# Four-layer graph neural network over 3125 nodes and 50000 edges

A Trainium2 kernel in raw Bass, and a series of changes to it. Each change is traced through the code, then its result is given.

The kernel ranks the edges into slots sorted by node, then runs its layers as stages, each a set of engine queues in its own `nc.Block()`. `sum_stage`, `attention_stage` and `head_stage` walk 416 slot tiles, the last two in groups of four: rows are gathered by DMA, TensorE sums messages through one-hot matmuls into PSUM banks, and VectorE adds each bank into `c.AGG`. Explicit semaphores order the engines, and VectorE also waits for its own results through `c.own` or a stage semaphore. In `attention_stage` the semaphore `s_add` counts the clearing of `c.AGG` as one and then every `add`, which frees the two banks of `b_m`. `output_stage` scales `c.AGG`, adds `b3`, applies an ELU through the double-buffered `low` and stores five chunks of five node tiles.

## The inputs

The reference program's inputs, by name, type and shape:

~~~text
x: float32 [3125, 256]
src: int32 [50000]
dst: int32 [50000]
edge_attr_64: float32 [50000, 64]
edge_type_8: int32 [50000]
edge_weight: float32 [50000]
L0_gnn_W1: float32 [256, 256]
L0_gnn_b1: float32 [256]
L0_gnn_W2: float32 [256, 256]
L0_gnn_b2: float32 [256]
L1_gnn_weight: float32 [8, 256, 256]
L1_gnn_gamma: float32 [256]
L1_gnn_beta: float32 [256]
L2_gnn_ln_g: float32 [256]
L2_gnn_ln_b: float32 [256]
L2_gnn_Wq: float32 [256, 256]
L2_gnn_bq: float32 [256]
L2_gnn_Wk: float32 [256, 256]
L2_gnn_bk: float32 [256]
L2_gnn_Wv: float32 [256, 256]
L2_gnn_bv: float32 [256]
L2_gnn_Wo: float32 [256, 256]
L2_gnn_bo: float32 [256]
L2_gnn_Wdk: float32 [256, 64]
L2_gnn_bdk: float32 [256]
L2_gnn_Wdv: float32 [256, 64]
L2_gnn_bdv: float32 [256]
L3_gnn_W: float32 [256, 64]
L3_gnn_Wl: float32 [4, 64]
L3_gnn_Wr: float32 [4, 64]
L3_gnn_b: float32 [64]
~~~

## The kernel

This version passes the check below. Parts that the changes do not touch are left out, as marked.

~~~python
import numpy as np
import concourse.bass as bass
import concourse.mybir as mybir
from contextlib import ExitStack
P = 128
N_NODES, N_EDGES, D, D_EDGE, N_RELS, HEADS, D_HEAD = 3125, 50000, 256, 64, 8, 4, 64
NODE_TILES = -(-N_NODES // P)
NODE_ROWS = NODE_TILES * P
PAD_NODE = NODE_ROWS - 1
LAST_ROWS = N_NODES - (NODE_TILES - 1) * P
EDGE_COLS = 8 * -(-N_EDGES // (8 * P))
EDGE_ROWS = EDGE_COLS * P
SLOT_TILES = (EDGE_COLS + NODE_TILES - 1) // 8 * 8
SLOTS = SLOT_TILES * P
ROW = D_EDGE + 2
PART_BITS = 10
PART = 1 << PART_BITS
AGG_W = D + HEADS
LN_EPS, BN_EPS, SUM_EPS = 1e-5, 1e-5, 1e-12
U = 8
UH = 16
G = 4
Q4 = UH // G
NK = 5
SCATTER_0 = 21
WORK = 12800
# ... lines 27 to 29 left out
ALU = mybir.AluOpType
ACT = mybir.ActivationFunctionType
AXX = mybir.AxisListType.X
assert PAD_NODE * 2 * P + P < PART * PART
assert EDGE_COLS * P + NODE_TILES * (P - 1) < (SLOT_TILES + 1) * P
BIAS = {}
# ... lines 36 to 40 left out
BIAS_W = _at
def wait(eng, sem, value):
    if isinstance(value, int) and value <= 0:
        return
    eng.wait_ge(sem, value)
def at(t, n=1):
    return bass.ds(t, n)
class Chip:
    def __init__(self, nc, ctx):
# ... lines 50 to 84 left out
        self.ix = sb("ix", [P, UH], i32)
        self.EL = sb("EL", [P, NODE_TILES, HEADS], f32)
        self.mv = sb("mv", [P, NODE_TILES, 2], f32)
        self.st = sb("st", [P, NODE_TILES, 6], f32)
# ... lines 89 to 99 left out
    def sb(self, name, shape, dt):
        return self.ctx.enter_context(self.nc.sbuf_tensor(name, shape, dt))
    def ps(self, name, shape, dt):
        return self.ctx.enter_context(self.nc.psum_tensor(name, shape, dt))
    def sem(self, name):
        return self.ctx.enter_context(self.nc.semaphore(name))
    def b(self, name):
        return self.bias[:, BIAS[name][0]:BIAS[name][1]]
# ... lines 108 to 129 left out
class Prep:
    def __init__(self, nc, c, ctx):
        def sb(name, shape, dt=f32):
            return ctx.enter_context(nc.sbuf_tensor(name, shape, dt))
# ... lines 134 to 143 left out
        self.scan3 = self.scan.rearrange("p (b t) -> p b t", b=NODE_TILES)
        agg = c.AGG[:, :, :].rearrange("p a b -> p (a b)")
        cols = [agg[:, k * EDGE_COLS:(k + 1) * EDGE_COLS] for k in range(14)]
        self.src, self.dst, self.typ = (a.bitcast(i32) for a in cols[0:3])
# ... lines 148 to 153 left out
class Ranks:
    def __init__(self, nc, c, prep, n, key, nt, banks):
        self.nc, self.c, self.prep, self.n, self.key, self.nt, self.banks = nc, c, prep, n, key, nt, banks
    def tensor(self, pe):
        nc, c, r = self.nc, self.c, self.prep
        below, all_, ends, tiles = self.banks
        B = NODE_TILES
# ... lines 161 to 168 left out
    def vector(self, v):
        nc, c, r, V = self.nc, self.c, self.prep, self.nc.vector
        below, all_, ends, tiles = self.banks
        B = NODE_TILES
        small = r.small
        cum, cnt, used, end, off, one_end = (small[:, j, 0:B] for j in range(6))
        def own(ins):
            v.wait_ge(c.own.sem, c.own(ins))
# ... lines 177 to 209 left out
def rank_stage(nc, c, src, dst, typ, wgt, att_rows, prep):
# ... lines 211 to 216 left out
    with nc.Block() as block:
        @block.sync
        def _(sp):
            for into, a in ((prep.w_in, wgt), (prep.dst, dst), (prep.src, src), (prep.typ, typ)):
                sp.dma_start(into, a[:, :]).then_inc(s_key, 16)
            sp.wait_ge(s_zero, 1)
            dest = att_rows.rearrange("(p r) c -> p (r c)", p=P)
            fills = SLOT_TILES // ztiles
            for k in range(fills):
                sp.dma_start(dest[:, k * ztiles * ROW:(k + 1) * ztiles * ROW], zeros).then_inc(s_fill, 16)
            sp.wait_ge(s_fill, 16 * fills)
# ... lines 228 to 230 left out
            def own(ins):
                n[0] += 1
                ins.then_inc(s_cst, 1)
                p.wait_ge(s_cst, n[0])
# ... lines 235 to 261 left out
        def _(act):
            act.wait_ge(s_turn, 1)
            act.wait_ge(s_const, 1)
            nc.scalar.activation(tF[2], tF[0], ACT.Sin, bias=c.eps[:, 1:2],
                                 scale=-2.0 * float(np.pi)).then_inc(s_sin, 1)
        @block.tensor
        def _(pe):
            pe.wait_ge(s_const, 12)
            ranks.tensor(pe)
        @block.vector
        def _(v):
            def own(ins):
                v.wait_ge(c.own.sem, c.own(ins))
            V = nc.vector
# ... lines 276 to 281 left out
            own(V.tensor_scalar(tF[1], tF[0], -1.0, 1.0, ALU.mult, ALU.add))
            V.tensor_tensor(tF[0], tF[0], tF[1], ALU.min).then_inc(s_turn, 1)
            own(V.tensor_scalar(tF[3], prep.w_in, 5.0, 0.5, ALU.is_lt, ALU.mult))
            v.wait_ge(s_sin, 1)
# ... lines 286 to 301 left out
class Scatter:
    UP, HP = 14, 7
    STEPS = EDGE_COLS // 14
    def __init__(self, nc, c, prep, attr, att_rows, rows, s_row, first, last):
        self.nc, self.c, self.prep, self.attr, self.att_rows, self.rows = nc, c, prep, attr, att_rows, rows
        self.s_row, self.first, self.last = s_row, first, last
        assert EDGE_COLS % self.UP == 0
        self.base = [c.rows_base[k] - 16 * first for k in range(self.UP)]
        self.ix_base = c.ix_base - 2 * first
        for k in range(self.UP):
            c.rows_base[k] += 16 * (last - first)
        c.ix_base += 2 * (last - first)
    def half(self, it, h):
        return range(self.HP * h, self.HP * h + self.HP), at(it * self.UP + self.HP * h, self.HP)
    def landed(self, eng, it, buffers):
        for k in buffers:
            eng.wait_ge(self.c.s_rows[k], it * 16 + self.base[k])
    def loop(self, eng, half):
        for h in range(2):
            half(self.first, h, True)
        with eng.Fori(self.first + 1, self.last) as it:
            for h in range(2):
                half(it, h, False)
    def sync(self, sp):
        def load(it, h, first):
            ks, cols = self.half(it, h)
            if not first:
                self.landed(sp, it, ks)
            sp.dma_start(self.rows[:, ks[0]:ks[-1] + 1, 0:D_EDGE], self.attr[:, cols, :]).then_inc(self.s_row[h], 16)
        self.loop(sp, load)
    def gpsimd(self, p):
        c, prep = self.c, self.prep
        def scatter(it, h, first):
            ks, cols = self.half(it, h)
            if not first:
                self.landed(p, it, ks)
            self.nc.gpsimd.tensor_copy(c.ix[:, ks[0]:ks[-1] + 1], prep.slot_d[:, cols])
            self.nc.gpsimd.tensor_copy(self.rows[:, ks[0]:ks[-1] + 1, D_EDGE:ROW],
                                       prep.carry[:, cols, :]).then_inc(c.s_ix, 1)
            p.wait_ge(self.s_row[h], it * 16 + 16)
            p.wait_ge(c.s_ix, it * 2 + (h + 1 + self.ix_base))
            p.sem_inc(c.s_go, 1)
# ... lines 344 to 348 left out
def edge_stage(nc, c, attr, x, weights, att_rows, table, prep, s_row, last):
# ... lines 350 to 364 left out
    with nc.Block() as block:
        @block.sync
        def _(sp):
            scatter.sync(sp)
        @block.gpsimd
        def _(p):
            scatter.gpsimd(p)
# ... lines 372 to 393 left out
        def _(act):
            for into, a in loads:
                act.dma_start(into, a).then_inc(s_load, 16)
            def scaled(it, first):
                for s in range(S4):
                    t = it * S4 + s
                    act.wait_ge(s_oh, t + 1)
                    if not first:
                        act.wait_ge(s_acc, t - S4 + 1)
                    for j in range(2):
                        if not by_vector(s, j):
                            ins = nc.scalar.activation(lo1[:, s, j, :], lo[:, s, :], ACT.Copy,
                                                       scale=prep.part[:, j, at(t)])
                    ins.then_inc(s_lo, 1)
            scaled(0, True)
            with act.Fori(1, EDGE_COLS // S4) as it:
                scaled(it, False)
            act.wait_ge(s_load, 16 * len(loads))
            layer.scalar(act)
        @block.vector
        def _(v):
            V = nc.vector
            def own(ins):
                v.wait_ge(c.own.sem, c.own(ins))
# ... lines 418 to 472 left out
        def own(ins):
            v.wait_ge(c.own.sem, c.own(ins))
# ... lines 475 to 493 left out
class GroupNorm:
    STEPS = 8
# ... lines 496 to 508 left out
    def variance(self, v, g):
        V = self.nc.vector
# ... lines 511 to 523 left out
    def scales(self, v, g):
        V = self.nc.vector
# ... lines 526 to 556 left out
class Product:
    TURNS = (0, 1, 0, 1, 7)
# ... lines 559 to 601 left out
    def take(self, eng, name, it, i, k):
        for q, (_, n, who, f) in enumerate(self.chunks):
            if who == name:
                eng.wait_ge(self.s_mm[q], i + 1)
                f(eng, it, i, k, self.c.bank[self.banks[q][k]][:, 0:n]).then_inc(self.s_ev[q], 1)
    def ahead(self, eng, name, begin, n, between=None):
        for i in range(n):
            begin(0, i, i)
# ... lines 610 to 618 left out
    def scalar(self, act, make, before=None, between=None):
        def begin(g, i, k):
            if before and k == 0:
                before(g)
            wait(act, self.s_tp, i - NK + 1)
            make(i, self.h[:, k, :]).then_inc(self.s_h, 1)
        self.ahead(act, "act", begin, 2, between)
    def vector(self, v, between=None):
        def begin(g, i, k):
            v.wait_ge(self.s_tp, i + 1)
            self.nc.vector.tensor_copy(self.hT[:, k, :, :].rearrange("p a b -> p (a b)"),
                                       self.c.bank[self.TURNS[k]][:, 0:2 * P]).then_inc(self.s_ht, 1)
# ... lines 631 to 636 left out
class Store:
# ... lines 638 to 641 left out
    def free(self, eng, it, k):
        wait(eng, self.s[k], it * 16 + self.base)
    def sync(self, sp):
        with sp.Fori(0, NODE_TILES // NK) as it:
            for k in range(NK):
                self.put(sp, it * NK + k, k)
        self.landed(sp)
# ... lines 649 to 655 left out
class LayerZero:
# ... lines 657 to 664 left out
    def keep_x(self, v, it, i, k, ps):
        V, x = self.nc.vector, self.c.X[:, at(i), :]
        V.tensor_tensor(x, ps.unsqueeze(1), x, ALU.add).then_inc(self.s_x, 1)
        v.wait_ge(self.s_x, i + 1)
        return V.tensor_tensor(x, x, self.b12.unsqueeze(1), ALU.add)
# ... lines 670 to 674 left out
    def vector(self, v):
        self.nc.vector.tensor_tensor(self.b12, self.c.b("b1"), self.c.b("b2"), ALU.add).then_inc(self.s_b, 1)
        self.norm.vector(v, self.c.X)
        v.wait_ge(self.s_b, 1)
        self.prod.vector(v)
    def scalar(self, act):
# ... lines 681 to 685 left out
    def tensor(self, pe):
        self.prod.tensor(pe)
def node_stage_1(nc, c, table, prep, attr, att_rows, s_row, first):
# ... lines 689 to 696 left out
    PB = 4
# ... lines 698 to 718 left out
    with nc.Block() as block:
        @block.vector
        def _(v):
            nc.vector.tensor_scalar(cinv[:], c.AGG[:, :, D], 1.0, None, ALU.max).then_inc(s_c, 1)
            v.wait_ge(s_c, 1)
            nc.vector.reciprocal(cinv[:], cinv[:]).then_inc(s_c, 1)
# ... lines 725 to 727 left out
            def own(ins):
                v.wait_ge(c.own.sem, c.own(ins))
            V = nc.vector
# ... lines 731 to 742 left out
        def _(act):
            prod.scalar(act, normed(nc, c, c.X, ACT.Relu), norm.scalar(act))
            store.put(act, NODE_TILES - 1, (NODE_TILES - 1) % NK)
            store.landed(act)
        @block.tensor
        def _(pe):
            prod.tensor(pe)
        @block.sync
        def _(sp):
            scatter.sync(sp)
            scatter.landed(sp, scatter.last, range(Scatter.UP))
            def load(it, k, first):
                if not first:
                    sp.wait_ge(s_pay, it * PB + (k - PB + 1))
                sp.dma_start(att[:, k, :, :], slot_rows[:, at(it * (PB * U) + k * U, U), :]).then_inc(s_at[k], 16)
            for k in range(PB):
                load(0, k, True)
            with sp.Fori(1, SLOT_TILES // (PB * U)) as it:
                for k in range(PB):
                    load(it, k, False)
        @block.gpsimd
        def _(p):
            scatter.gpsimd(p)
            with p.Fori(0, SLOT_TILES // (PB * U)) as it:
                for k in range(PB):
                    p.wait_ge(s_at[k], it * 16 + 16)
                    p.sem_inc(c.s_go, 1)
                    nc.gpsimd.tensor_copy(payload[:, at(it * (PB * U) + k * U, U)],
                                          att[:, k, :, ROW - 1]).then_inc(s_pay, 1)
def batch_norm_stage(nc, c):
# ... lines 773 to 777 left out
    with nc.Block() as block:
        @block.tensor
        def _(pe):
            def column_sums(bank, of, ready=None):
                for g, (i0, i1) in enumerate(chunks):
                    if ready:
                        pe.wait_ge(ready, g + 1)
                    for i in range(i0, i1):
                        ones = c.ones if i < NODE_TILES - 1 else c.ones_last
                        mm = nc.tensor.matmul(bank[:, 0:D], ones[:], of[:, i, 0:D], start=(i == 0),
                                              stop=(i == NODE_TILES - 1))
                mm.then_inc(s_sum, 1)
            column_sums(c.bank[0], c.AGG)
            column_sums(c.bank[1], sq, s_sq)
        @block.scalar
        def _(act):
            act.wait_ge(s_sum, 1)
            nc.scalar.mul(neg_mean, c.bank[0][:, 0:D], -1.0 / N_NODES).then_inc(s_nm, 1)
            for g, (i0, i1) in enumerate(chunks):
                act.wait_ge(s_cen, g + 1)
                nc.scalar.activation(sq[:, i0:i1, :], c.AGG[:, i0:i1, 0:D], ACT.Square).then_inc(s_sq, 1)
            act.wait_ge(s_sum, 2)
            nc.scalar.activation(scale, c.bank[1][:, 0:D], ACT.Sqrt, bias=c.eps[:, 2:3],
                                 scale=1.0 / N_NODES).then_inc(s_std, 1)
        @block.gpsimd
        def _(p):
            nc.gpsimd.tensor_tensor(c.X[:, :, :], c.X[:, :, :],
                                    c.b("beta").unsqueeze(1).broadcast_to([P, NODE_TILES, D]),
                                    ALU.add).then_inc(s_x, 1)
        @block.vector
        def _(v):
            def own(ins):
                v.wait_ge(c.own.sem, c.own(ins))
            def rows(ap):
                return ap.unsqueeze(1).broadcast_to([P, NK, D])
            v.wait_ge(s_nm, 1)
            for i0, i1 in chunks:
                a = c.AGG[:, i0:i1, 0:D]
                nc.vector.tensor_tensor(a, a, rows(neg_mean), ALU.add).then_inc(s_cen, 1)
            v.wait_ge(s_std, 1)
            own(nc.vector.reciprocal(scale, scale))
            own(nc.vector.tensor_tensor(scale, scale, c.b("gamma"), ALU.mult))
            v.wait_ge(s_x, 1)
            scaled = []
            for i0, i1 in chunks:
                a = c.AGG[:, i0:i1, 0:D]
                scaled.append(c.own(nc.vector.tensor_tensor(a, a, rows(scale), ALU.mult)))
            for (i0, i1), done in zip(chunks, scaled):
                v.wait_ge(c.own.sem, done)
                x = c.X[:, i0:i1, :]
                nc.vector.tensor_tensor(x, x, c.AGG[:, i0:i1, 0:D], ALU.add)
def node_stage_2(nc, c, table):
    cv = Carve(c.work)
    out = cv(NK, 2 * D)
    H = c.AGG
# ... lines 833 to 842 left out
    def row(k):
        return q[:, k, :].unsqueeze(1)
    def parts_scalar(act):
        def f(it, k):
# ... lines 847 to 872 left out
    with nc.Block() as block:
        @block.vector
        def _(v):
            norm.vector(v, c.X)
            norm2.vector(v, H, lambda v, i: v.wait_ge(s_h, i + 1))
            parts = parts_vector(v)
            prod.vector(v, parts)
            for k in range(4):
                parts(NODE_TILES // NK, k)
        @block.gpsimd
        def _(p):
            def rows_and_x(it, k):
                i, rows, x = it * NK + k, prod.h[:, k, :], c.X[:, at(it * NK + k), :]
                p.wait_ge(prod.s_h, i + 1)
                nc.gpsimd.tensor_tensor(rows, rows, c.b("ln_g"), ALU.mult).then_inc(s_g, 1)
                nc.gpsimd.tensor_tensor(x, x, H[:, at(i), 0:D], ALU.add).then_inc(s_x, 1)
                p.wait_ge(s_g, i + 1)
                nc.gpsimd.tensor_tensor(rows, rows, c.b("ln_b"), ALU.add).then_inc(s_hn, 1)
                p.wait_ge(s_x, i + 1)
                p.sem_inc(c.s_go, 1)
                nc.gpsimd.tensor_tensor(x, x, c.b("bo").unsqueeze(1), ALU.add)
            with p.Fori(0, NODE_TILES // NK) as it:
                for k in range(NK):
                    rows_and_x(it, k)
        @block.scalar
        def _(act):
            norm.scalar(act)
            norm.ready(act)
            make = normed(nc, c, c.X, ACT.Relu)
            with act.Fori(0, NODE_TILES) as i:
                make(i, flat(H[:, at(i), 0:D])).then_inc(s_h, 1)
            norm2.scalar(act)
            norm2.ready(act)
            parts = parts_scalar(act)
            prod.scalar(act, normed(nc, c, H, ACT.Identity), between=parts)
            for k in range(3):
                parts(NODE_TILES // NK, k)
        @block.tensor
        def _(pe):
            prod.tensor(pe, s_hn)
        @block.sync
        def _(sp):
            store.sync(sp)
class HeadProduct(Product):
    def second(self, pe, i, k):
        wlr, n, _, _ = self.chunks[1]
        pe.wait_ge(self.s_ev[0], i + 1)
        self.bank_free(pe, 1, i, k)
        self.nc.tensor.matmul(self.c.bank[self.banks[1][k]][:, 0:n], self.xT[0:D_HEAD, k, :], wlr, start=True,
                              stop=True).then_inc(self.s_mm[1], 1)
    def products(self, pe, i, k):
        w = self.chunks[0][0]
        self.bank_free(pe, 0, i, k)
        for z in range(2):
            mm = self.nc.tensor.matmul(self.c.bank[self.banks[0][k]][0:D_HEAD, 0:P], w[:, z, :], self.hT[:, k, z, :],
                                       start=(z == 0), stop=(z == 1))
        mm.then_inc(self.s_mm[0], 1)
# ... lines 930 to 946 left out
def node_stage_3(nc, c, table):
    cv = Carve(c.work)
    xT = cv(NK, P)
    out = cv(NK, D_HEAD + 2 * HEADS)
    s_el = c.sem("s_n3_el")
    norm = Norm(nc, c)
    def add_x(v, it, i, k, ps):
        return nc.vector.tensor_tensor(c.X[:, at(i), :], ps.unsqueeze(1), c.X[:, at(i), :], ALU.add)
    def keep_xT(act, it, i, k, ps):
        return nc.scalar.copy(xT[0:D_HEAD, k, :], ps[0:D_HEAD, :])
    def keep_rows(act, it, i, k, ps):
        store.free(act, it, k)
        return nc.scalar.copy(out[:, k, :], ps)
    back = Product(nc, c, "n3o", cv, [(c.wo, D, "dve", add_x)])
    prod = HeadProduct(nc, c, "n3", cv, [(c.w3, P, "act", keep_xT),
                                         (c.wlr[:, :], D_HEAD + 2 * HEADS, "act", keep_rows)])
    prod.xT = xT
    store = Store(c, lambda k: out[:, k, 0:D_T3], table, [prod.s_ev[1], s_el])
    with nc.Block() as block:
        @block.vector
        def _(v):
            def stats_before(it, k):
                i = it * NK + k
                if not (isinstance(i, int) and i == 0):
                    v.wait_ge(back.s_ev[0], i)
                    norm.stats(v, c.X, i - 1)
            back.vector(v, stats_before)
            v.wait_ge(back.s_ev[0], NODE_TILES)
            norm.stats(v, c.X, NODE_TILES - 1)
            norm.vector(v)
            prod.vector(v)
        @block.scalar
        def _(act):
            back.scalar(act, lambda i, o: nc.scalar.copy(o, flat(c.AGG[:, at(i), 0:D])))
            norm.scalar(act)
            norm.ready(act)
            prod.scalar(act, normed(nc, c, c.X, ACT.Relu))
        @block.tensor
        def _(pe):
            back.tensor(pe)
            prod.tensor(pe)
        @block.gpsimd
        def _(p):
            with p.Fori(0, NODE_TILES // NK) as it:
                for k in range(NK):
                    i = it * NK + k
                    p.wait_ge(prod.s_ev[1], i + 1)
                    nc.gpsimd.tensor_copy(c.EL[:, at(i), :], out[:, k, D_T3:D_T3 + HEADS].unsqueeze(1)).then_inc(s_el, 1)
        @block.sync
        def _(sp):
            store.sync(sp)
def output_stage(nc, c, out):
    cv = Carve(c.work)
    CH = NK
    low = cv(2, CH * D)
    rinv = c.sb("rinv", [P, NODE_TILES, HEADS], f32)
    s_low, s_exp, s_y, s_o = c.sem("s_out_low"), c.sem("s_out_exp"), c.sem("s_out_y"), c.sem("s_out_dma")
    s_m, s_b = c.sem("s_out_mean"), c.sem("s_out_bias")
    n_ch = NODE_TILES // CH
    def heads(g):
        return c.AGG[:, g * CH:(g + 1) * CH, 0:D].rearrange("p i (h d) -> p i h d", h=HEADS)
    with nc.Block() as block:
        @block.vector
        def _(v):
            def own(ins):
                v.wait_ge(c.own.sem, c.own(ins))
            V = nc.vector
            own(V.tensor_scalar(rinv[:, :, :], c.AGG[:, :, D:D + HEADS], SUM_EPS, None, ALU.max))
            own(V.reciprocal(rinv[:, :, :], rinv[:, :, :]))
            def begin(g):
                i0, i1 = g * CH, (g + 1) * CH
                yh = heads(g)
                V.tensor_tensor(yh, yh, rinv[:, i0:i1, :].unsqueeze(3).broadcast_to([P, CH, HEADS, D_HEAD]),
                                ALU.mult).then_inc(s_m, 1)
            def middle(g):
                v.wait_ge(s_b, g + 1)
                if g >= 2:
                    v.wait_ge(s_y, g - 1)
                V.tensor_scalar(low[:, g % 2, :].rearrange("p (a b) -> p a b", a=CH),
                                c.AGG[:, g * CH:(g + 1) * CH, 0:D], 0.0, None, ALU.min).then_inc(s_low, 1)
            def end(g):
                y = c.AGG[:, g * CH:(g + 1) * CH, 0:D]
                x = c.X[:, g * CH:(g + 1) * CH, :]
                e = low[:, g % 2, :].rearrange("p (a b) -> p a b", a=CH)
                v.wait_ge(s_exp, g + 1)
                own(V.scalar_tensor_tensor(out=y, in0=y, scalar=0.0, in1=e, op0=ALU.max, op1=ALU.add))
                V.scalar_tensor_tensor(out=x, in0=y, scalar=-1.0, in1=x, op0=ALU.add, op1=ALU.add).then_inc(s_y, 1)
            begin(0)
            begin(1)
            middle(0)
            for g in range(n_ch):
                if g + 2 < n_ch:
                    begin(g + 2)
                if g + 1 < n_ch:
                    middle(g + 1)
                end(g)
        @block.gpsimd
        def _(p):
            for g in range(n_ch):
                p.wait_ge(s_m, g + 1)
                nc.gpsimd.tensor_tensor(heads(g), heads(g), c.b("b3").unsqueeze(1).unsqueeze(1).broadcast_to(
                    [P, CH, HEADS, D_HEAD]), ALU.add).then_inc(s_b, 1)
        @block.scalar
        def _(act):
            for g in range(n_ch):
                act.wait_ge(s_low, g + 1)
                nc.scalar.activation(low[:, g % 2, :], low[:, g % 2, :], ACT.Exp).then_inc(s_exp, 1)
        @block.sync
        def _(sp):
            for g in range(n_ch):
                sp.wait_ge(s_y, g + 1)
                full = CH if g < n_ch - 1 else CH - 1
                r0 = g * CH * P
                sp.dma_start(out[r0:r0 + full * P, :].rearrange("(i p) d -> p i d", p=P),
                             c.X[:, g * CH:g * CH + full, :]).then_inc(s_o, 16)
            sp.dma_start(out[(NODE_TILES - 1) * P:N_NODES, :], c.X[0:LAST_ROWS, NODE_TILES - 1, :]).then_inc(s_o, 16)
            sp.wait_ge(s_o, 16 * (n_ch + 1))
class Gather:
    def __init__(self, nc, c, idx, table, rows, n=U):
        self.nc, self.c, self.idx, self.table, self.rows, self.n = nc, c, idx, table, rows, n
# ... lines 1067 to 1093 left out
def edge_loop(eng, body, n=U):
    last = SLOT_TILES // n - 1
    body(0, True, False)
    with eng.Fori(1, last) as it:
        body(it, False, False)
    body(last, False, True)
# ... lines 1100 to 1110 left out
def sum_stage(nc, c, name, idx, lo, nt, table, counted):
    W = D + 1 if counted else D
    cv = Carve(c.work)
    rows, onehot = cv(U, W), cv(U, P)
    s_0, s_oh, s_mm, s_add = c.sem(f"s_{name}_zero"), c.sem(f"s_{name}_oh"), c.sem(f"s_{name}_mm"), c.sem(f"s_{name}_add")
    gather = Gather(nc, c, idx, table, lambda k: rows[:, k, 0:D])
    with nc.Block() as block:
        @block.gpsimd
        def _(p):
            gather.gpsimd(p, s_mm)
        @block.scalar
        def _(act):
            gather.copy_indices(act, 0, 0)
            gather.copy_indices(act, 0, 1)
            with act.Fori(1, SLOT_TILES // U) as it:
                for h in range(2):
                    gather.copy_indices(act, it, h)
        @block.tensor
        def _(pe):
            pe.wait_ge(s_0, 2)
            def body(it, first, last):
                for k in range(U):
                    t = it * U + k
                    gather.landed(pe, it, k)
                    pe.wait_ge(s_oh, t + 1)
                    wait(pe, s_add, t - G + 1)
                    nc.tensor.matmul(c.bank[k % G][:, 0:W], onehot[:, k, :], rows[:, k, :], start=True,
                                     stop=True).then_inc(s_mm, 1)
            edge_loop(pe, body)
        @block.vector
        def _(v):
            V = nc.vector
            if counted:
                V.memset(rows[:, :, D:W], 1.0).then_inc(s_0, 1)
            else:
                v.sem_inc(s_0, 1)
            V.memset(c.AGG[:, :, :], 0.0).then_inc(s_0, 1)
            regs = [v.alloc_register(f"{name}_nt{k}") for k in range(U)]
            def build(t, k):
                V.tensor_scalar(onehot[:, k, :], c.iota_f[:], lo[:, at(t)], None, ALU.is_equal).then_inc(s_oh, 1)
# ... lines 1151 to 1153 left out
            def body(it, first, last):
                v.load(regs, nt[0:1, at(it * U, U)])
                for k in range(U):
# ... lines 1157 to 1159 left out
                    if not (last and k + G >= U):
                        build(t + G, (k + G) % U)
                    wait(v, s_add, t)
                    sums = c.AGG[:, at(node_tile), 0:W]
                    V.tensor_tensor(sums, c.bank[k % G][:, 0:W].unsqueeze(1), sums, ALU.add).then_inc(s_add, 1)
            edge_loop(v, body)
def attention_stage(nc, c, table, att_rows):
    cv = Carve(c.work)
    kv = c.wrel[:, :, :].rearrange("p a (b c) -> p (a b) c", c=2 * D)
    assert 2 * N_RELS * D == U * 2 * D
    dkv = cv(G, 2 * D)
    prod, scratch = cv(2, D), cv(D)
    msg = cv(U, D)
    att = cv(UH, ROW)
    attT, nodeT = cv(2, G, P), cv(2, G, P, dt=bf16)
    onehot = cv(UH, P, dt=bf16)
    weighted = cv(G, P)
    dot, act_dot, weight = cv(UH), cv(UH), cv(UH)
    assert cv.n <= Q3_AT
    s_att = [c.sem(f"s_l2_att{q}") for q in range(Q4)]
    (s_0, s_oh, s_tr, s_cp, s_dk, s_q, s_si, s_t1, s_dot, s_msg, s_msg_v, s_sd, s_w, s_wo, s_mm, s_add) = (
        c.sem(f"s_l2_{n}") for n in ("zero", "oh", "tr", "cp", "dk", "q", "si", "t1", "dot", "msg", "msg_v", "sd", "w",
                                     "wo", "mm", "add"))
    gather = Gather(nc, c, c.idx_d2, table, lambda k: kv[:, k, :])
    b_oT = c.bank[0][:, 0:G * P // 2].bitcast(bf16).rearrange("p (a b) -> p a b", a=G)
    b_aT, b_d, b_q, b_m = c.bank[1], (c.bank[2], c.bank[3]), (c.bank[4], c.bank[5]), (c.bank[6], c.bank[7])
    def loop_steps(eng, step):
        def body(it, first, last):
            for q in range(Q4):
                step(it, q)
        edge_loop(eng, body, UH)
    def steps(eng, step):
        step(0, -1)
        loop_steps(eng, step)
    def message_made(eng, g, j):
        if j == G - 1:
            wait(eng, s_msg_v, g + 1)
        else:
            wait(eng, s_msg, g * (G - 1) + (j + 1))
    with nc.Block() as block:
        @block.gpsimd
        def _(p):
            def message(it8, k, gathers):
                t, g, j = it8 * U + k, it8 * (U // G) + k // G, k % G
                if j < G - 1:
                    gather.landed(p, it8, k)
                    p.wait_ge(s_si, t + 1)
                    wait(p, s_mm, t - U + 1)
                    nc.gpsimd.tensor_tensor(msg[:, k, :], kv[:, k, D:2 * D], dkv[:, j, D:2 * D],
                                            ALU.mult).then_inc(s_msg, 1)
                if gathers:
                    if k % G == 0:
                        p.wait_ge(gather.s_ix, it8 * (U // G) + (gather.ix_base + U // G + k // G + 1))
                    p.wait_ge(s_t1, t + 1)
                    message_made(p, g, j)
                    p.sem_inc(gather.s_go, 1)
                    gather.issue(p, k)
# ... lines 1217 to 1226 left out
            for k in range(U):
                message(last, k, False)
        @block.sync
        def _(sp):
            def load(it, q):
                g = it * Q4 + q
                wait(sp, s_w, g - Q4 + 1)
                sp.dma_start(att[:, G * q:G * q + G, :],
                             att_rows[:, at(g * G, G), :]).then_inc(s_att[q], 16)
            for q in range(Q4):
                load(0, q)
            with sp.Fori(1, SLOT_TILES // UH) as it:
                for q in range(Q4):
                    load(it, q)
        @block.tensor
        def _(pe):
            pe.wait_ge(s_0, 1)
            regs = [pe.alloc_register(f"l2_pe_nt{k}") for k in range(UH)]
            def turn(a):
                if not a.lives:
                    return
                pe.wait_ge(s_oh, a.tile(0) + G)
# ... lines 1249 to 1255 left out
            def dots(a, j):
                if not a.lives:
                    return
                t = a.tile(j)
# ... lines 1260 to 1272 left out
            def sums(a, j):
                if not a.lives:
                    return
                t = a.tile(j)
                pe.wait_ge(s_wo, t + 1)
                message_made(pe, a.g, j)
                wait(pe, s_add, t)
                nc.tensor.matmul(b_m[j % 2][:, 0:D], weighted[:, j, :], msg[:, a.slots[j] % U, :], start=True,
                                 stop=True).then_inc(s_mm, 1)
            turn(Group(0, 0))
            def step(it, q):
                dots(Group(it, q, 1), 0)
                sums(Group(it, q, -1), 2)
                dots(Group(it, q, 1), 1)
                sums(Group(it, q, -1), 3)
                turn(Group(it, q, 2))
                dots(Group(it, q, 1), 2)
                sums(Group(it, q), 0)
                dots(Group(it, q, 1), 3)
                sums(Group(it, q), 1)
            steps(pe, step)
            for j in (2, 3):
                sums(Group(SLOT_TILES // UH - 1, Q4 - 1), j)
        @block.scalar
        def _(act):
# ... lines 1298 to 1306 left out
            def silu(a, j):
                if not a.lives:
                    return
                t = a.tile(j)
# ... lines 1311 to 1314 left out
            def silu_dot(a):
                if not a.lives:
                    return
                act.wait_ge(s_dot, a.tile(0) + G)
# ... lines 1319 to 1321 left out
            def weigh(a, j):
# ... lines 1323 to 1325 left out
                wait(act, s_mm, a.tile(j) - G + 1)
# ... lines 1327 to 1330 left out
            copy(Group(0, 0))
            def step(it, q):
                silu(Group(it, q, 1), 0)
                silu_dot(Group(it, q))
                silu(Group(it, q, 1), 1)
                weigh(Group(it, q), 0)
                a = Group(it, q, 3)
                if a.lives:
                    it8, k = a.at8(0)
                    gather.copy_indices(act, it8, k // G)
                copy(Group(it, q, 2))
                silu(Group(it, q, 1), 2)
                weigh(Group(it, q), 1)
                silu(Group(it, q, 1), 3)
                weigh(Group(it, q), 2)
                weigh(Group(it, q), 3)
            steps(act, step)
        @block.vector
        def _(v):
            V = nc.vector
            V.memset(attT[D_EDGE:D_EDGE + 1, :, :, :], 1.0).then_inc(s_0, 1)
            regs = [v.alloc_register(f"l2_nt{k}") for k in range(UH)]
            def build(a, j):
                if not a.lives:
                    return
                wait(v, s_wo, a.tile(j) - UH + 1)
                V.tensor_scalar(onehot[:, a.slots[j], :], c.iota_b[:], c.lo_d[:, at(a.tile(j))], None,
                                ALU.is_equal).then_inc(s_oh, 1)
            def q_times_k(a, j):
                if not a.lives:
                    return
                t = a.tile(j)
                it8, k = a.at8(j)
                gather.landed(v, it8, k)
                v.wait_ge(s_q, t + 1)
                wait(v, s_dot, t - 1)
                V.tensor_tensor(prod[:, j % 2, :], b_q[j % 2][:, 0:D], kv[:, k, 0:D], ALU.mult).then_inc(s_t1, 1)
            def times_dk(a, j):
                if not a.lives:
                    return
                t, k = a.tile(j), a.slots[j]
# ... lines 1372 to 1377 left out
            def message(a, j):
                if not a.lives:
                    return
                it8, k = a.at8(j)
                wait(v, s_mm, a.tile(j) - U + 1)
                V.tensor_tensor(msg[:, k, :], kv[:, k, D:2 * D], dkv[:, j, D:2 * D], ALU.mult).then_inc(s_msg_v, 1)
            def weights(a):
                if not a.lives:
                    return
                v.wait_ge(s_sd, a.g + 1)
                s0, s1 = a.slots[0], a.slots[-1] + 1
                V.tensor_tensor(weight[:, s0:s1], act_dot[:, s0:s1], att[:, s0:s1, D_EDGE], ALU.mult).then_inc(s_w, 1)
            def add(a, j):
                if not a.lives:
                    return
                t = a.tile(j)
                node_tile = v.snap(regs[a.slots[j]], min_val=0, max_val=NODE_TILES - 1)
                v.wait_ge(s_mm, t + 1)
                v.wait_ge(s_add, t + 1)
                o = c.AGG[:, at(node_tile), 0:D]
                V.tensor_tensor(o, b_m[j % 2][:, 0:D].unsqueeze(1), o, ALU.add).then_inc(s_add, 1)
            for q in range(2):
                for j in range(G):
                    build(Group(0, q), j)
            def step(it, q):
                for j in range(G):
                    q_times_k(Group(it, q, 1), j)
                    add(Group(it, q, -1), j + 1) if j < 3 else add(Group(it, q), 0)
                    if j == 2 and q == 0:
                        v.load(regs, c.nt_d[0:1, at(it * UH, UH)])
                    build(Group(it, q, 3), j)
                    times_dk(Group(it, q, 1), j)
                    if j == 0:
                        weights(Group(it, q))
                message(Group(it, q, 1), G - 1)
            step(0, -1)
            V.memset(c.AGG[:, :, :], 0.0).then_inc(s_add, 1)
            loop_steps(v, step)
            for j in (1, 2, 3):
                add(Group(SLOT_TILES // UH - 1, Q4 - 1), j)
def head_stage(nc, c, table):
    cv = Carve(c.work)
    rows, msg, onehot, nodeT = cv(UH, D_T3), cv(UH, AGG_W), cv(UH, P), cv(2, G, P)
    z, z2 = cv(2, G, HEADS), cv(2, G, HEADS)
    s_0, s_oh, s_tr, s_cp, s_el, s_z, s_lk, s_e, s_msg, s_mm, s_add = (
        c.sem(f"s_l3_{n}") for n in ("zero", "oh", "tr", "cp", "el", "z", "lk", "e", "msg", "mm", "add"))
    gather = Gather(nc, c, c.idx_s, table, lambda k: rows[:, k, :], UH)
    b_oT, b_el, b_m = (c.bank[0], c.bank[1]), (c.bank[2], c.bank[3]), c.bank[4:8]
    def steps(eng, step):
        def body(it, first, last):
            for q in range(Q4):
                step(it, q)
        edge_loop(eng, body, UH)
    with nc.Block() as block:
        @block.gpsimd
        def _(p):
            gather.gpsimd(p, s_msg)
        @block.tensor
        def _(pe):
            regs = [pe.alloc_register(f"l3_pe_nt{k}") for k in range(UH)]
            def turn(a):
                if not a.lives:
                    return
                pe.wait_ge(s_oh, a.tile(0) + G)
# ... lines 1442 to 1445 left out
            def el(a):
# ... lines 1447 to 1452 left out
                for j, k in enumerate(a.slots):
                    node_tile = pe.snap(regs[k], min_val=0, max_val=NODE_TILES - 1)
                    mm = nc.tensor.matmul(b_el[a.q % 2][:, j * HEADS:(j + 1) * HEADS], nodeT[:, a.q % 2, j, :],
                                          c.EL[:, at(node_tile), :], start=True, stop=True)
                mm.then_inc(s_el, 1)
            def sums(a):
                for j, k in enumerate(a.slots):
                    pe.wait_ge(s_msg, a.tile(j) + 1)
                    wait(pe, s_add, a.tile(j) - G + 1)
# ... lines 1462 to 1465 left out
            el(Group(0, 0))
            def step(it, q):
                el(Group(it, q, 1))
                turn(Group(it, q, 2))
                sums(Group(it, q))
            steps(pe, step)
        @block.scalar
        def _(act):
# ... lines 1474 to 1490 left out
            exp(Group(0, 0))
            def step(it, q):
                copy(Group(it, q, 2))
                exp(Group(it, q, 1))
                if not isinstance(it, int) or it < SLOT_TILES // UH - 1:
                    gather.copy_indices(act, it + 1, q)
            steps(act, step)
        @block.vector
        def _(v):
            V = nc.vector
            V.memset(c.AGG[:, :, :], 0.0).then_inc(s_0, 1)
            v.wait_ge(s_0, 1)
            regs = [v.alloc_register(f"l3_nt{k}") for k in range(UH)]
            def build(a, j):
                if not a.lives:
                    return
                wait(v, s_mm, a.tile(j) - UH + 1)
                V.tensor_scalar(onehot[:, a.slots[j], :], c.iota_f[:], c.lo_s[:, at(a.tile(j))], None,
                                ALU.is_equal).then_inc(s_oh, 1)
            def leaky(a):
# ... lines 1511 to 1514 left out
                v.wait_ge(s_el, a.g + 1)
                V.tensor_tensor(z[:, a.q % 2, :, :], b_el[a.q % 2][:, 0:G * HEADS].rearrange("p (a b) -> p a b", a=G),
                                rows[:, a.slots[0]:a.slots[-1] + 1, D_HEAD:D_T3], ALU.add).then_inc(s_z, 1)
                v.wait_ge(s_z, a.g + 1)
                wait(v, s_e, a.g - 1)
                V.scalar_tensor_tensor(out=z2[:, a.q % 2, :, :], in0=z[:, a.q % 2, :, :], scalar=0.2,
                                       in1=z[:, a.q % 2, :, :], op0=ALU.mult, op1=ALU.max).then_inc(s_lk, 1)
            def message(a, j):
                v.wait_ge(s_e, a.g + 1)
                k = a.slots[j]
                V.tensor_tensor(msg[:, k, 0:D].rearrange("p (h d) -> p h d", h=HEADS),
                                rows[:, k, 0:D_HEAD].unsqueeze(1).broadcast_to([P, HEADS, D_HEAD]),
                                msg[:, k, D:AGG_W].unsqueeze(2).broadcast_to([P, HEADS, D_HEAD]),
                                ALU.mult).then_inc(s_msg, 1)
            def add(a, j):
                if not a.lives:
                    return
                node_tile = v.snap(regs[a.slots[j]], min_val=0, max_val=NODE_TILES - 1)
                v.wait_ge(s_mm, a.tile(j) + 1)
                wait(v, s_add, a.tile(j))
                o = c.AGG[:, at(node_tile), :]
                V.tensor_tensor(o, b_m[j][:, 0:AGG_W].unsqueeze(1), o, ALU.add).then_inc(s_add, 1)
            for q in range(3):
                for j in range(G):
                    build(Group(0, q), j)
            leaky(Group(0, 0))
            def step(it, q):
                for j in range(G):
                    message(Group(it, q), j)
                    add(Group(it, q, -1), j)
                    if j == G - 1 and q == 0:
                        v.load(regs, c.nt_s[0:1, at(it * UH, UH)])
                    build(Group(it, q, 3), j)
                    if j == 1:
                        leaky(Group(it, q, 1))
            steps(v, step)
            for j in range(G):
                add(Group(SLOT_TILES // UH - 1, Q4 - 1), j)
def program(nc, src, dst, typ, wgt, attr, x, w12, wrel, wqkv, wo, wd, w3, wlr, bias, out):
    def dram(name, shape):
        return nc.dram_tensor(name, shape, f32, kind="Internal").ap()
# ... lines 1556 to 1558 left out
    with ExitStack() as ctx:
        c = Chip(nc, ctx)
        weights = [(c.w12[:, :, :], w12.rearrange("(z p) n -> p z n", p=P)),
# ... lines 1562 to 1564 left out
                   (c.wd[:, :], wd), (c.w3[:, :, :], w3.rearrange("(z p) n -> p z n", p=P)),
                   (c.wlr[:, :], wlr), (c.bias[:, :], bias.broadcast_to([P, BIAS_W]))]
        s_row = [c.sem(f"s_row{h}") for h in range(2)]
        with ExitStack() as ctx2:
# ... lines 1569 to 1580 left out
def kernel(x, src, dst, edge_attr_64, edge_type_8, edge_weight, L0_gnn_W1, L0_gnn_b1, L0_gnn_W2, L0_gnn_b2,
# ... lines 1582 to 1595 left out
    ins = {
# ... lines 1597 to 1603 left out
        "w3": np.asarray(L3_gnn_W),
        "wlr": np.concatenate([np.eye(D_HEAD, dtype=np.float32), turned(L3_gnn_Wr, L3_gnn_Wl)], axis=1),
        "bias": np.concatenate([np.asarray(a) for a in (
            L0_gnn_b1, L0_gnn_b2, L1_gnn_gamma, L1_gnn_beta, L2_gnn_ln_g, L2_gnn_ln_b, L2_gnn_bq, L2_gnn_bk,
# ... lines 1608 to 1610 left out
    aps = {k: nc.dram_tensor("in_" + k, a.shape, mybir.dt.from_np(a.dtype), kind="ExternalInput").ap()
           for k, a in ins.items()}
    out = nc.dram_tensor("out_0", (N_NODES, D), f32, kind="ExternalOutput").ap()
# ... lines 1614 to 1618 left out
~~~

## The check

Each version is built for the chip and then run in the instruction-level simulator with its race detector on. The run must end, and the outputs must be finite and agree with the reference within bounds. A version can fail by a data race (a PSUM bank conflict among them), a semaphore race, a deadlock, NaN or inf, wrong values, a read of memory that it has not written, or a refusal by the build. The simulator fills memory that was never written with NaN and refuses most reads of bytes that still belong to an earlier tile.

## Change 1, to the kernel above

~~~diff
--- before.py
+++ after.py
@@ -322,7 +322,7 @@
         with eng.Fori(self.first + 1, self.last) as it:
             for h in range(2):
                 half(it, h, False)
-    def sync(self, sp):
+    def sync(self, sp, after_first=None):
         def load(it, h, first):
             ks, cols = self.half(it, h)
             if not first:
@@ -1001,10 +1001,7 @@
     low = cv(2, CH * D)
     rinv = c.sb("rinv", [P, NODE_TILES, HEADS], f32)
     s_low, s_exp, s_y, s_o = c.sem("s_out_low"), c.sem("s_out_exp"), c.sem("s_out_y"), c.sem("s_out_dma")
-    s_m, s_b = c.sem("s_out_mean"), c.sem("s_out_bias")
     n_ch = NODE_TILES // CH
-    def heads(g):
-        return c.AGG[:, g * CH:(g + 1) * CH, 0:D].rearrange("p i (h d) -> p i h d", h=HEADS)
     with nc.Block() as block:
         @block.vector
         def _(v):
@@ -1014,16 +1011,16 @@
             own(V.tensor_scalar(rinv[:, :, :], c.AGG[:, :, D:D + HEADS], SUM_EPS, None, ALU.max))
             own(V.reciprocal(rinv[:, :, :], rinv[:, :, :]))
             def begin(g):
-                i0, i1 = g * CH, (g + 1) * CH
-                yh = heads(g)
-                V.tensor_tensor(yh, yh, rinv[:, i0:i1, :].unsqueeze(3).broadcast_to([P, CH, HEADS, D_HEAD]),
-                                ALU.mult).then_inc(s_m, 1)
-            def middle(g):
-                v.wait_ge(s_b, g + 1)
+                y = c.AGG[:, g * CH:(g + 1) * CH, 0:D]
+                for i in range(g * CH, (g + 1) * CH):
+                    yh = c.AGG[:, i, 0:D].rearrange("p (h d) -> p h d", h=HEADS)
+                    own(V.tensor_tensor(yh, yh, rinv[:, i, :].unsqueeze(2).broadcast_to([P, HEADS, D_HEAD]),
+                                        ALU.mult))
+                    own(V.tensor_tensor(yh, yh, c.b("b3").unsqueeze(1).broadcast_to([P, HEADS, D_HEAD]), ALU.add))
                 if g >= 2:
                     v.wait_ge(s_y, g - 1)
-                V.tensor_scalar(low[:, g % 2, :].rearrange("p (a b) -> p a b", a=CH),
-                                c.AGG[:, g * CH:(g + 1) * CH, 0:D], 0.0, None, ALU.min).then_inc(s_low, 1)
+                V.tensor_scalar(low[:, g % 2, :].rearrange("p (a b) -> p a b", a=CH), y, 0.0, None,
+                                ALU.min).then_inc(s_low, 1)
             def end(g):
                 y = c.AGG[:, g * CH:(g + 1) * CH, 0:D]
                 x = c.X[:, g * CH:(g + 1) * CH, :]
@@ -1032,20 +1029,10 @@
                 own(V.scalar_tensor_tensor(out=y, in0=y, scalar=0.0, in1=e, op0=ALU.max, op1=ALU.add))
                 V.scalar_tensor_tensor(out=x, in0=y, scalar=-1.0, in1=x, op0=ALU.add, op1=ALU.add).then_inc(s_y, 1)
             begin(0)
-            begin(1)
-            middle(0)
             for g in range(n_ch):
-                if g + 2 < n_ch:
-                    begin(g + 2)
                 if g + 1 < n_ch:
-                    middle(g + 1)
+                    begin(g + 1)
                 end(g)
-        @block.gpsimd
-        def _(p):
-            for g in range(n_ch):
-                p.wait_ge(s_m, g + 1)
-                nc.gpsimd.tensor_tensor(heads(g), heads(g), c.b("b3").unsqueeze(1).unsqueeze(1).broadcast_to(
-                    [P, CH, HEADS, D_HEAD]), ALU.add).then_inc(s_b, 1)
         @block.scalar
         def _(act):
             for g in range(n_ch):
@@ -1183,14 +1170,12 @@
     gather = Gather(nc, c, c.idx_d2, table, lambda k: kv[:, k, :])
     b_oT = c.bank[0][:, 0:G * P // 2].bitcast(bf16).rearrange("p (a b) -> p a b", a=G)
     b_aT, b_d, b_q, b_m = c.bank[1], (c.bank[2], c.bank[3]), (c.bank[4], c.bank[5]), (c.bank[6], c.bank[7])
-    def loop_steps(eng, step):
+    def steps(eng, step):
         def body(it, first, last):
             for q in range(Q4):
                 step(it, q)
+        step(0, -1)
         edge_loop(eng, body, UH)
-    def steps(eng, step):
-        step(0, -1)
-        loop_steps(eng, step)
     def message_made(eng, g, j):
         if j == G - 1:
             wait(eng, s_msg_v, g + 1)
@@ -1349,6 +1334,7 @@
         def _(v):
             V = nc.vector
             V.memset(attT[D_EDGE:D_EDGE + 1, :, :, :], 1.0).then_inc(s_0, 1)
+            V.memset(c.AGG[:, :, :], 0.0).then_inc(s_add, 1)
             regs = [v.alloc_register(f"l2_nt{k}") for k in range(UH)]
             def build(a, j):
                 if not a.lives:
@@ -1410,9 +1396,7 @@
                     if j == 0:
                         weights(Group(it, q))
                 message(Group(it, q, 1), G - 1)
-            step(0, -1)
-            V.memset(c.AGG[:, :, :], 0.0).then_inc(s_add, 1)
-            loop_steps(v, step)
+            steps(v, step)
             for j in (1, 2, 3):
                 add(Group(SLOT_TILES // UH - 1, Q4 - 1), j)
 def head_stage(nc, c, table):
~~~

The change does `output_stage`'s head scaling and `b3` bias on the vector engine tile by tile, dropping the gpsimd block, and zeroes `c.AGG` in `attention_stage` before `step(0, -1)`. Two things are to be checked: whether each half of `low` is rewritten only after `end` has read it, and whether the early memset keeps the `s_add` count that `add` and `sums` expect.

`begin(g)` passes its ten scale and bias operations through `own(...)`, so all five tiles are scaled and biased when `y` goes through `ALU.min` into `low[:, g % 2, :]`. That half was last used by chunk `g - 2`: by the in-place `ACT.Exp`, and by the first `scalar_tensor_tensor` of `end(g - 2)`. `end(g - 2)` waits for that `Exp` with `s_exp`, waits for its own first operation, and then its second one brings `s_y` to `g - 1`.

From `g = 2` on, `begin` waits `v.wait_ge(s_y, g - 1)`, exactly that count. The loop issues `begin(2)` after `end(0)`, so the increment always stands earlier in the queue. Neither half is overwritten early, and the wait is met.

In `attention_stage` the vector block holds one memset with `.then_inc(s_add, 1)`, and the `add` of tile `t` raises `s_add` from `t + 1` to `t + 2`. `add` waits for `t + 1`: the memset and adds 0 to `t - 1`. `sums` waits for `t`: the memset and adds up to `t - 2`, the last reader of `b_m[j % 2]`. Both counts hold. Each stage runs in its own `nc.Block()`, and `head_stage` already opens its vector block with the same memset of `c.AGG` and no wait before it, so the early memset also comes after the earlier stage's last use of `c.AGG`.

Verdict: it passes the check.

Result: the version passed the check.

## Change 2, on top of change 1

~~~diff
--- before.py
+++ after.py
@@ -322,7 +322,7 @@
         with eng.Fori(self.first + 1, self.last) as it:
             for h in range(2):
                 half(it, h, False)
-    def sync(self, sp, after_first=None):
+    def sync(self, sp):
         def load(it, h, first):
             ks, cols = self.half(it, h)
             if not first:
@@ -1001,7 +1001,10 @@
     low = cv(2, CH * D)
     rinv = c.sb("rinv", [P, NODE_TILES, HEADS], f32)
     s_low, s_exp, s_y, s_o = c.sem("s_out_low"), c.sem("s_out_exp"), c.sem("s_out_y"), c.sem("s_out_dma")
+    s_m, s_b = c.sem("s_out_mean"), c.sem("s_out_bias")
     n_ch = NODE_TILES // CH
+    def heads(g):
+        return c.AGG[:, g * CH:(g + 1) * CH, 0:D].rearrange("p i (h d) -> p i h d", h=HEADS)
     with nc.Block() as block:
         @block.vector
         def _(v):
@@ -1170,12 +1173,14 @@
     gather = Gather(nc, c, c.idx_d2, table, lambda k: kv[:, k, :])
     b_oT = c.bank[0][:, 0:G * P // 2].bitcast(bf16).rearrange("p (a b) -> p a b", a=G)
     b_aT, b_d, b_q, b_m = c.bank[1], (c.bank[2], c.bank[3]), (c.bank[4], c.bank[5]), (c.bank[6], c.bank[7])
-    def steps(eng, step):
+    def loop_steps(eng, step):
         def body(it, first, last):
             for q in range(Q4):
                 step(it, q)
+        edge_loop(eng, body, UH)
+    def steps(eng, step):
         step(0, -1)
-        edge_loop(eng, body, UH)
+        loop_steps(eng, step)
     def message_made(eng, g, j):
         if j == G - 1:
             wait(eng, s_msg_v, g + 1)
@@ -1334,7 +1339,6 @@
         def _(v):
             V = nc.vector
             V.memset(attT[D_EDGE:D_EDGE + 1, :, :, :], 1.0).then_inc(s_0, 1)
-            V.memset(c.AGG[:, :, :], 0.0).then_inc(s_add, 1)
             regs = [v.alloc_register(f"l2_nt{k}") for k in range(UH)]
             def build(a, j):
                 if not a.lives:
@@ -1396,7 +1400,9 @@
                     if j == 0:
                         weights(Group(it, q))
                 message(Group(it, q, 1), G - 1)
-            steps(v, step)
+            step(0, -1)
+            V.memset(c.AGG[:, :, :], 0.0).then_inc(s_add, 1)
+            loop_steps(v, step)
             for j in (1, 2, 3):
                 add(Group(SLOT_TILES // UH - 1, Q4 - 1), j)
 def head_stage(nc, c, table):
~~~

The change puts the memset of `c.AGG` in `attention_stage` back after `step(0, -1)`, splits `loop_steps` from `steps`, and restores `s_m`, `s_b` and `heads` in `output_stage`. Two things are to be checked: whether no `add` touches `c.AGG` or waits on `s_add` before the memset, and whether no wait in `output_stage` depends on `s_m` or `s_b`.

In `step(0, -1)` the vector block calls `add(Group(it, q, -1), j + 1)` and `add(Group(it, q), 0)`. These name groups -2 and -1, which do not exist, so `if not a.lives: return` leaves before the wait on `s_add` and before `c.AGG`. The memset then brings `s_add` to 1, and the first live `add`, tile 0 in `step(0, 0)`, waits for 1.

On TensorE, `sums` of tile 0 calls `wait(pe, s_add, 0)`, which returns at once. Tile 1 waits for 1, and it stands in `step(0, 0)`, behind the `dots` of group 0 that VectorE's `step(0, -1)` works on. The memset therefore does not wait on any `sums`, and tile `t` still waits for the memset plus adds 0 to `t - 2`.

In `output_stage` the waits are on `c.own.sem`, `s_y`, `s_exp`, `s_low` and `s_o`. `begin` increments `s_low` once per chunk, `Exp` gives `s_exp`, `end` gives `s_y`, and six stores give `s_o` its 96. `s_m`, `s_b` and `heads` are only declared, so no queue can stop on them.

Verdict: it passes the check.

Result: the version passed the check.

## Change 3, on top of change 1

This one passes the check and is taken as given; a later change starts from it.

~~~diff
--- before.py
+++ after.py
@@ -1001,7 +1001,10 @@
     low = cv(2, CH * D)
     rinv = c.sb("rinv", [P, NODE_TILES, HEADS], f32)
     s_low, s_exp, s_y, s_o = c.sem("s_out_low"), c.sem("s_out_exp"), c.sem("s_out_y"), c.sem("s_out_dma")
+    s_m, s_b = c.sem("s_out_mean"), c.sem("s_out_bias")
     n_ch = NODE_TILES // CH
+    def heads(g):
+        return c.AGG[:, g * CH:(g + 1) * CH, 0:D].rearrange("p i (h d) -> p i h d", h=HEADS)
     with nc.Block() as block:
         @block.vector
         def _(v):
~~~

## Change 4, to the kernel above

~~~diff
--- before.py
+++ after.py
@@ -1349,6 +1349,7 @@
         def _(v):
             V = nc.vector
             V.memset(attT[D_EDGE:D_EDGE + 1, :, :, :], 1.0).then_inc(s_0, 1)
+            V.memset(c.AGG[:, :, :], 0.0).then_inc(s_add, 1)
             regs = [v.alloc_register(f"l2_nt{k}") for k in range(UH)]
             def build(a, j):
                 if not a.lives:
~~~

The change adds a memset of `c.AGG` that increments `s_add` at the start of the vector block in `attention_stage`, and keeps the one after `step(0, -1)`. Two things are to be checked: whether the wait on `s_add` in `add` still covers the preceding `add` into `c.AGG`, and whether the wait in `sums` still covers the last read of `b_m[j % 2]`.

The vector block now increments `s_add` twice before any `add`: once at its start and once after `step(0, -1)`. The `add` of tile `t` therefore raises `s_add` from `t + 2` to `t + 3`. Its own wait, `v.wait_ge(s_add, t + 1)`, is met by two memsets and adds 0 to `t - 2`, so it no longer covers the `add` of tile `t - 1`. Tile 1 passes on the two memsets alone.

`sums` writes `b_m[j % 2]`, the bank that tile `t - 2` used, after `wait(pe, s_add, t)`. With one memset, `t` meant that the `add` of tile `t - 2` was complete. With two it means tile `t - 3`. Tile 2 waits for 2, which the memsets supply, so its matmul may write `c.bank[6]` while the `add` of tile 0 still reads it.

This is met before the loosened `add`: `sums` of tile 2 directly follows `dots` of tile 8 in TensorE's queue, while `add` of tile 1 stands behind `q_times_k` of tile 8. The Trainium skill's PSUM page makes two engines in one bank and quadrant a collision error.

Verdict: it fails with a data race.

Result: the version failed with a data race.

~~~text
PsumBankConflict: PSUM bank conflict (core 0): PE WRITE(bank6) and the earlier DVE READ(bank6) both use PSUM bank 6, partitions 0-31, and nothing orders them: the earlier instruction is DVE instruction #3264 and engine PE is only synchronized with DVE instructions through #3259. Two engines may not access one 2048-byte PSUM bank within the same 32-partition quadrant at the same time, reads included and whether or not their bytes overlap (here partitions 0-127 on DVE and 0-127 on PE): the bank is one single-ported RAM per partition and the hardware does not arbitrate. On trn2 the NEFF runs to completion and NRT reports TRAINIUM_NC_ERROR_TYPE_PSUM_COLLISION (NRT_EXEC_COMPLETED_WITH_ERR, code 1004), a colliding read can return corrupted data and a colliding Activation or DVE write is mostly dropped; measured for every pairing of a PE write, an Activation read or write and a DVE read or write in one block, clean across quadrants and across banks. Order the two with a semaphore wait, or put them on different banks. (neuron-cc's scheduler fences such pairs, in a pass concourse does not run; Tile serializes the accesses to each PSUM bank.)
[cut]
~~~

## Change 5, to the kernel above

~~~diff
--- before.py
+++ after.py
@@ -1349,6 +1349,7 @@
         def _(v):
             V = nc.vector
             V.memset(attT[D_EDGE:D_EDGE + 1, :, :, :], 1.0).then_inc(s_0, 1)
+            V.memset(c.AGG[:, :, :], 0.0).then_inc(s_add, 1)
             regs = [v.alloc_register(f"l2_nt{k}") for k in range(UH)]
             def build(a, j):
                 if not a.lives:
@@ -1410,9 +1411,7 @@
                     if j == 0:
                         weights(Group(it, q))
                 message(Group(it, q, 1), G - 1)
-            step(0, -1)
-            V.memset(c.AGG[:, :, :], 0.0).then_inc(s_add, 1)
-            loop_steps(v, step)
+            steps(v, step)
             for j in (1, 2, 3):
                 add(Group(SLOT_TILES // UH - 1, Q4 - 1), j)
 def head_stage(nc, c, table):
~~~

The change moves the memset of `c.AGG` in `attention_stage` from after `step(0, -1)` to the start of the vector block, and runs the loop through `steps(v, step)`. Two things are to be checked: whether nothing still needs the old contents of `c.AGG` when the memset runs, and whether `s_add` still counts one memset plus the adds that `add` and `sums` wait for.

Each stage runs in its own `nc.Block()`, and stages take over `c.AGG` without a semaphore between them: the tensor block of `batch_norm_stage` starts on `column_sums(c.bank[0], c.AGG)` with no wait. The memset at the start of the vector block therefore comes after the earlier stage has finished with `c.AGG`.

Inside the stage, `step` runs the same functions for all 104 groups. In the kernel above the memset precedes `q_times_k`, `times_dk` and `message` of every group but the first, so those functions cannot depend on old contents, and `build` reads only `c.iota_b` and `c.lo_d`. The adds in `step(0, -1)` name groups below 0 and return at `if not a.lives`. Nothing needs the old values.

`steps(v, step)` is `step(0, -1)` followed by `loop_steps`, and the later memset is deleted, so exactly one memset increments `s_add`. Add `t` raises it from `t + 1` to `t + 2`. `add` waits for `t + 1`, which is the memset and every earlier add. `sums` waits for `t`, which is the memset and adds 0 to `t - 2`, the last reader of its bank. Tile 0 waits for 1, the memset itself.

Verdict: it passes the check.

Result: the version passed the check.

## Change 6, on top of change 3

~~~diff
--- before.py
+++ after.py
@@ -322,7 +322,7 @@
         with eng.Fori(self.first + 1, self.last) as it:
             for h in range(2):
                 half(it, h, False)
-    def sync(self, sp, after_first=None):
+    def sync(self, sp):
         def load(it, h, first):
             ks, cols = self.half(it, h)
             if not first:
@@ -1337,7 +1337,6 @@
         def _(v):
             V = nc.vector
             V.memset(attT[D_EDGE:D_EDGE + 1, :, :, :], 1.0).then_inc(s_0, 1)
-            V.memset(c.AGG[:, :, :], 0.0).then_inc(s_add, 1)
             regs = [v.alloc_register(f"l2_nt{k}") for k in range(UH)]
             def build(a, j):
                 if not a.lives:
~~~

The change deletes the memset of `c.AGG` with its `s_add` increment from the vector block of `attention_stage`, and drops the `after_first` parameter of `Scatter.sync`. Two things are to be checked: whether `s_add` reaches the `t + 1` that the first `add` waits for, and whether `c.AGG` holds zeros when the first sums are added to it.

`add` for tile `t` waits `v.wait_ge(s_mm, t + 1)` and `v.wait_ge(s_add, t + 1)`, and only then issues the instruction that increments `s_add`. The deleted memset supplied the first count. Tile 0 now needs `s_add` at 1 while it is 0, and the remaining increments are on the adds themselves, the first of which stands behind this very wait.

`sums` of tile 0 has `wait(pe, s_add, 0)`, which returns, so `s_mm` reaches 1 and VectorE stops in `step(0, 0)` at the wait on `s_add`. TensorE stops at `sums` of tile 1, which also needs 1, ahead of `dots` of tile 8. VectorE never reaches `message` of group 1, so gpsimd's `message_made` lacks the second count of `s_msg_v`. It never reaches `weights` of group 1 either, so sync's `load` of group 5 lacks `s_w` at 2. The stage deadlocks.

Without the memset `c.AGG` would also keep an earlier stage's values, such as the `H = c.AGG` of `node_stage_2`. That fault is never met, because the first sum into `c.AGG` lies behind the stuck wait.

Verdict: it deadlocks.

Result: the version deadlocked.

~~~text
DeadlockException: Deadlock detected!
simulate(): machine quiescent with 9 timeline(s) still parked — deadlock:
  Core 0: DVE waits for an instruction of its own.
  The program has branches, so an instruction said to be still to come may never run.
  Core 0: DVE is stuck at I-13346 (FusedRegOps, just before kernel.py:1386): s_l2_add (Sem222) is 0 and must be >= 1. DVE I-8347 (TensorTensor, kernel.py:1386) would add 1, but comes 1 instruction after this wait, on the same engine; 47 more instructions would add to it.
  Core 0: ACT is stuck at I-7693 (EventSemaphore, just before kernel.py:1302): s_l2_dk (Sem211) is 8 and must be >= 9. PE I-6088 (Matmult, kernel.py:1253) would add 1, but comes 2 instructions after I-6085, where PE is stuck; 39 more instructions would add to it.
[cut]
~~~
